# A change to a kernel

A Trainium2 kernel in Tile. Each change is traced through the code before it is run; then its result is given, and at the end why.

## The inputs

The reference program's inputs, by name, type and shape:

~~~text
L0_attn_x: float32 [4, 1024, 128]
L0_attn_W_in: float32 [128, 512]
L0_attn_conv_w: float32 [256, 4]
L0_attn_conv_b: float32 [256]
L0_attn_W_xproj: float32 [256, 40]
L0_attn_W_dt: float32 [8, 256]
L0_attn_b_dt: float32 [256]
L0_attn_A_log: float32 [256, 16]
L0_attn_D: float32 [256]
L0_attn_W_out: float32 [256, 128]
L0_ffn_wg: float32 [128, 8]
L0_ffn_w1: float32 [8, 128, 512]
L0_ffn_b1: float32 [8, 512]
L0_ffn_w2: float32 [8, 512, 128]
L0_ffn_b2: float32 [8, 128]
L1_attn_Wq: float32 [128, 128]
L1_attn_Wk: float32 [128, 128]
L1_attn_Wv: float32 [128, 128]
L1_attn_Wo: float32 [128, 128]
L1_attn_Wf1: float32 [128, 8]
L1_attn_Wf2: float32 [8, 128]
L1_attn_Wg1: float32 [128, 8]
L1_attn_Wg2: float32 [8, 128]
L1_attn_norm_weight: float32 [128]
L1_ffn_phi_w: float32 [2048, 128]
L1_ffn_phi_b: float32 [2048]
L1_ffn_expert_w: float32 [64, 128, 128]
L1_ffn_expert_b: float32 [64, 128]
~~~

## The kernel

This version passes the check below. Parts that the changes do not touch are left out, as marked.

~~~python
from contextlib import ExitStack
from types import SimpleNamespace
import concourse.bass as bass
import concourse.tile as tile
from concourse import mybir
from concourse._compat import with_exitstack
from concourse.masks import make_identity, make_upper_triangular
F32 = mybir.dt.float32
I32 = mybir.dt.int32
BF16 = mybir.dt.bfloat16
AF = mybir.ActivationFunctionType
ALU = mybir.AluOpType
AX = mybir.AxisListType
PSUM = bass.MemoryType.PSUM
DRAM = bass.MemoryType.DRAM
P = 128
B, S, D = 4, 1024, 128
T = B * S
NT = T // P
EPS = 1e-5
E, K, H, CAP = 8, 2, 512, 1024
NHC = H // P
NSLOT = E * CAP
NSB = NSLOT // P
DI, DS, DC, DR = 256, 16, 4, 8
NC = DI // P
XO = (0, 32, 64)
POOL_STATES = frozenset(n for n in range(DS) if n * 6 % DS >= 6)
NE, PS = 64, 32
NS = NE * PS
NSC = NS // P
NH, HD = 16, 8
GO = 32
ENGINES = {
    mybir.EngineType.PE, mybir.EngineType.DVE, mybir.EngineType.Activation,
    mybir.EngineType.Pool,
}
COLS = {}
# ... lines 39 to 49 left out
NCOLS = _n
@with_exitstack
def macaron_kernel(ctx: ExitStack, tc: tile.TileContext, a: dict, out: bass.AP):
    nc = tc.nc
    const = ctx.enter_context(tc.tile_pool(name="const", bufs=1))
    small = ctx.enter_context(tc.tile_pool(name="small", bufs=2))
    dram = ctx.enter_context(tc.tile_pool(name="dram", bufs=1, space=DRAM))
    x = const.tile([P, NT, D], F32, name="x")
    x_in = a["x"].rearrange("b (j p) d -> p (b j) d", p=P)
    for j in range(0, NT, 4):
        nc.sync.dma_start(out=x[:, j : j + 4, :], in_=x_in[:, j : j + 4, :])
    def load(name, shape, pool=const, eng=nc.scalar):
        t = pool.tile(shape, F32, name=name, tag=name)
        eng.dma_start(out=t, in_=a[name])
        return t
    cols = load("cols", [P, NCOLS])
    wg = load("wg", [D, E])
    ident = const.tile([P, P], F32, name="ident")
    make_identity(nc, ident)
    eps_t = const.tile([P, 1], F32, name="eps_t")
    nc.gpsimd.memset(eps_t, EPS)
    half_t = const.tile([P, 1], F32, name="half_t")
    nc.gpsimd.memset(half_t, -0.5)
    y2_d = dram.tile([K * T + NSLOT, D], F32, name="y2_d")
    zero = const.tile([P, 512], F32, name="zero")
    nc.gpsimd.memset(zero, 0.0)
    nc.sync.dma_start(
        out=y2_d[: K * T, :].rearrange("(p r) d -> p (r d)", p=P).rearrange(
            "p (r c) -> p r c", c=512
        ),
        in_=zero.unsqueeze(1).to_broadcast([P, K * T * D // P // 512, 512]),
    )
    def ln_begin(tag):
        return (
            const.tile([P, NT, 2], F32, name=f"mv{tag}"),
            const.tile([P, NT], F32, name=f"rstd{tag}"),
            const.tile([P, NT], F32, name=f"nmr{tag}"),
        )
    def ln_sums(ln, j0, n=4):
        for j in range(j0, j0 + n):
            st = small.tile([P, 6], F32, name="st", bufs=4)
            nc.vector.bn_stats(st, x[:, j, :])
            nc.vector.bn_aggr(ln[0][:, j, :], st)
    def ln_eps(ln, j0, n=4):
        nc.vector.tensor_scalar(
            ln[1][:, j0 : j0 + n], ln[0][:, j0 : j0 + n, 1], EPS, None, ALU.add
        )
    def ln_stats(ln, j0, n=4):
        ln_sums(ln, j0, n)
        ln_eps(ln, j0, n)
    def ln_pow(ln, j0, n=4):
        js = slice(j0, j0 + n)
        nc.gpsimd.tensor_tensor(
            ln[1][:, js], ln[1][:, js], half_t.to_broadcast([P, n]), ALU.pow
        )
    def ln_minus(ln, j0, n=4):
        mv, rstd, nmr = ln
        js = slice(j0, j0 + n)
        nc.vector.scalar_tensor_tensor(
            nmr[:, js], mv[:, js, 0], -1.0, rstd[:, js], ALU.mult, ALU.mult
        )
    def ln_root(ln, j0, n=4):
        ln_pow(ln, j0, n)
        ln_minus(ln, j0, n)
    def ln_group(ln, j0):
        ln_stats(ln, j0)
        ln_root(ln, j0)
    def ln_stats_act(ln, j0, n=4):
        mv, rstd, nmr = ln
        js = slice(j0, j0 + n)
        junk = small.tile([P, D], F32, name="junk")
# ... lines 121 to 130 left out
    def ln_root_pool(ln, j0, n=4):
        _, rstd, nmr = ln
        js = slice(j0, j0 + n)
        nc.gpsimd.tensor_tensor(
            rstd[:, js], rstd[:, js], half_t.to_broadcast([P, n]), ALU.pow
        )
        nc.gpsimd.tensor_tensor(nmr[:, js], nmr[:, js], rstd[:, js], ALU.mult)
# ... lines 138 to 151 left out
    def ln_apply(dst, j, ln):
        _, rstd, nmr = ln
        nc.scalar.activation(
            dst, x[:, j, :], AF.Identity, bias=nmr[:, j : j + 1], scale=rstd[:, j : j + 1]
        )
    def moe_routes(tag, tp):
        xn_d = dram.tile([T, D], F32, name=f"xn_d{tag}")
        def iota(name, shape, pattern, base=0, mult=0, dtype=F32):
            t = tp.tile(shape, dtype, name=name)
            nc.gpsimd.iota(
                t, pattern, base=base, channel_multiplier=mult,
                allow_small_or_imprecise_dtypes=True,
            )
            return t
        tri_f = tp.tile([P, P], F32, name="tri_f")
        make_upper_triangular(nc, tri_f, val=1.0, diag=False)
        tri = tp.tile([P, P], BF16, name="tri")
        nc.gpsimd.tensor_copy(tri, tri_f)
        ones = tp.tile([P, P], BF16, name="ones")
# ... lines 171 to 175 left out
        keep = tp.tile([P, E, K * NT], F32, name="keep")
        nc.gpsimd.memset(keep, 1.0)
        nc.gpsimd.memset(keep[:, :, 0:1], 0.0)
        mask = tp.tile([P, E, 1 + K * NT], BF16, name="mask")
# ... lines 180 to 183 left out
        m = tp.tile([P, K, NT], F32, name="m")
        t1 = tp.tile([P, NT], F32, name="t1")
        end = tp.tile([P, K, NT], F32, name="end")
        sc = tp.tile([P, NT, E], F32, name="sc")
        eq = tp.tile([P, NT, E], F32, name="eq")
        xn_v = xn_d.rearrange("(j p) d -> p j d", p=P)
        lgs = tp.tile([P, NT, E], F32, name="lgs")
        def tiles(j, ln, eng, xp, ps, tag=None):
            xn = xp.tile([P, 4, D], F32, name="xr")
            for i in range(4):
                ln_apply(xn[:, i, :], j + i, ln)
            yield
            pt = ps.tile([P, 4, P], F32, name="pt", tag=tag or "pt")
            for i in range(4):
                nc.tensor.transpose(pt[:, i, :], xn[:, i, :], ident)
            yield
            eng.dma_start(out=xn_v[:, j : j + 4, :], in_=xn)
            xT = xp.tile([P, 4, P], F32, name="xrT")
            nc.scalar.copy(xT, pt)
            yield
            lg = ps.tile([P, 4, E], F32, name="lg", tag=tag or "lg")
            for i in range(4):
                nc.tensor.matmul(lg[:, i, :], xT[:, i, :], wg, start=True, stop=True)
            yield
            nc.scalar.copy(lgs[:, j : j + 4, :], lg)
            yield
        def top_two(j0, w):
            js = slice(j0, j0 + w)
            lg = lgs[:, js, :]
            bc = [P, w, E]
            rev_b = rev.unsqueeze(1).to_broadcast(bc)
            s_, q_ = lg, eq[:, js, :]
            for k in range(K):
                o = 1 + k * NT + js.start
                mk = mask[:, :, o : o + w].rearrange("p e j -> p j e")
                nc.vector.tensor_reduce(m[:, k, js], s_, AX.X, ALU.max)
                nc.vector.tensor_tensor(
                    q_, s_, m[:, k, js].unsqueeze(2).to_broadcast(bc), ALU.is_equal
                )
                nc.vector.tensor_tensor(q_, q_, rev_b, ALU.mult)
                nc.vector.tensor_reduce(t1[:, js], q_, AX.X, ALU.max)
                t1_b = t1[:, js].unsqueeze(2).to_broadcast(bc)
                nc.vector.tensor_tensor(mk, rev_b, t1_b, ALU.is_equal)
                if k + 1 < K:
                    nc.vector.scalar_tensor_tensor(
                        sc[:, js, :], mk, -1e30, s_, ALU.mult, ALU.add
                    )
                    s_ = sc[:, js, :]
                nc.vector.tensor_scalar(
                    end[:, k, js], t1[:, js], -float(CAP), float((E + 1) * CAP),
                    ALU.mult, ALU.add,
                )
        def slots(src, dest, gate):
            with ExitStack() as s1:
                sp = s1.enter_context(tc.tile_pool(name=f"rslot{tag}", bufs=1))
                wk = s1.enter_context(tc.tile_pool(name=f"rwork{tag}", bufs=4))
                ps1 = s1.enter_context(tc.tile_pool(name=f"rps1{tag}", bufs=1, space=PSUM))
                colp = ps1.tile([P, P], F32, name="colp")
                nc.scalar.copy(colp, col)
                C = K * NT
                tot = ps1.tile([P, E * C], F32, name="tot")
                nc.tensor.matmul(tot, ones, mask[:, :, 0:C], start=True, stop=True)
                pre = ps1.tile([P, E * C], F32, name="pre")
                nc.tensor.matmul(pre, tri, mask[:, :, 1:], start=True, stop=True)
                pos = sp.tile([P, E * C], F32, name="pos")
# ... lines 249 to 254 left out
                slot = sp.tile([P, C], F32, name="slot")
# ... lines 256 to 259 left out
                full = sp.tile([P, C], F32, name="full")
                nc.vector.tensor_tensor(full, slot, end_f, ALU.is_ge)
                slot_i = sp.tile([P, C], I32, name="slot_i")
# ... lines 263 to 265 left out
                hl_i = sp.tile([P, 2, C], I32, name="hl_i")
                nc.vector.tensor_scalar(hl_i[:, 0, :], slot_i, P - 1, None, ALU.bitwise_and)
                nc.vector.tensor_scalar(hl_i[:, 1, :], slot_i, 7, None, ALU.logical_shift_right)
                hl = sp.tile([P, 2, C], BF16, name="hl")
                nc.vector.tensor_copy(hl, hl_i)
                inv = ps1.tile([P, 2, NSB], F32, name="inv")
                W = 8
                for c0 in range(0, C, W):
                    cs = slice(c0, c0 + W)
                    lo = wk.tile([P, W, P], BF16, name="lo")
# ... lines 276 to 280 left out
                    hi = wk.tile(hb, BF16, name="hi")
# ... lines 282 to 285 left out
                    hv = wk.tile([P, W, 2, NSB], BF16, name="hv")
# ... lines 287 to 295 left out
                none = sp.tile([P, NSB], F32, name="none")
                nc.vector.tensor_scalar(none, inv[:, 1, :], 0.0, None, ALU.is_equal)
                nc.vector.tensor_tensor(none, none, spare, ALU.mult)
                row = sp.tile([P, NSB], F32, name="row")
# ... lines 300 to 305 left out
                d = sp.tile([P, NT], F32, name="d")
                nc.gpsimd.tensor_tensor(d, m[:, 1, :], m[:, 0, :], ALU.subtract)
                nc.scalar.activation(d, d, AF.Exp)
                g1 = sp.tile([P, NT], F32, name="g1")
# ... lines 310 to 316 left out
    def moe_experts(w1, w2, b2, tag, xn_d, src, dest):
        with ExitStack() as s1:
            gp = s1.enter_context(tc.tile_pool(name=f"gath{tag}", bufs=20))
            wk = s1.enter_context(tc.tile_pool(name=f"ework{tag}", bufs=3))
            ps = s1.enter_context(tc.tile_pool(name=f"eps{tag}", bufs=2, space=PSUM))
            psh = s1.enter_context(tc.tile_pool(name=f"epsh{tag}", bufs=4, space=PSUM))
            NBLK = NSB // 4
            gs, dTs, hTs, eos = {}, {}, {}, {}
            spacer = wk.tile([P, 1], F32, name="spacer")
            def gather(c):
                gs[c] = gp.tile([P, D], F32, name="g")
                nc.gpsimd.indirect_dma_start(
                    out=gs[c], out_offset=None, in_=xn_d,
                    in_offset=bass.IndirectOffsetOnAxis(ap=src[:, c : c + 1], axis=0),
                )
            def scatter(c):
                d = nc.gpsimd.indirect_dma_start(
                    out=y2_d,
                    out_offset=bass.IndirectOffsetOnAxis(ap=dest[:, c : c + 1], axis=0),
                    in_=eos[c // 4][:, c % 4, :], in_offset=None,
                )
                tc.declare_no_dep(d.ins, group=f"rows{tag}", reason="rows of their own")
                tc.add_to_no_dep_group(f"rows{tag}", d.ins)
            def turn(blk):
                pt = ps.tile([P, 4, P], F32, name="pt")
                for i in range(4):
                    nc.tensor.transpose(pt[:, i, :], gs.pop(blk * 4 + i), ident)
                dTs[blk] = wk.tile([P, 4 * P], F32, name="dT")
                nc.vector.tensor_copy(dTs[blk], pt.rearrange("p i q -> p (i q)"))
            def hidden(blk):
                e = blk * 4 * P // CAP
                dT = dTs.pop(blk)
                hT = hTs[blk] = wk.tile([P, NHC, 4 * P], F32, name="hT")
                for hc in range(NHC):
                    ph = psh.tile([P, 4 * P], F32, name="ph")
# ... lines 352 to 358 left out
            def output(blk):
                e = blk * 4 * P // CAP
                hT = hTs.pop(blk)
                po = ps.tile([P, 4, D], F32, name="po")
# ... lines 363 to 368 left out
                eos[blk] = wk.tile([P, 4, D], F32, name="eo", bufs=4)
# ... lines 370 to 372 left out
            AHEAD = 4
# ... lines 374 to 394 left out
    def combine(gate, ln, n=2, tag=None):
        y_v = y2_d[: K * T, :].rearrange("(k j p) d -> p k j d", k=K, p=P)
        ys = {}
        def bring(j, yp):
            if j < NT:
                y = ys[j] = yp.tile([P, K, 4, D], F32, name="y", tag=tag or "y")
                for k in range(K):
                    nc.sync.dma_start(out=y[:, k, :, :], in_=y_v[:, k, j : j + 4, :])
        def second(j, i):
            nc.vector.scalar_tensor_tensor(
                ys[j][:, 1, i, :], ys[j][:, 1, i, :], gate[:, 1, j + i : j + i + 1],
                x[:, j + i, :], ALU.mult, ALU.add,
            )
# ... lines 408 to 436 left out
        return bring, pieces
    def run(pieces):
        for _ in pieces:
            pass
    def mamba_layer(ln, ln_next, first, route, rxp):
        HB = 512
        NJ = HB // P
        bc_d = dram.tile([B, 2, 2, DS, HB], F32, name="bc_d")
        with ExitStack() as s:
            wp = s.enter_context(tc.tile_pool(name="mw", bufs=1))
            xp = s.enter_context(tc.tile_pool(name="mx", bufs=2))
            bp = s.enter_context(tc.tile_pool(name="mb", bufs=2))
            tp = s.enter_context(tc.tile_pool(name="mtmp", bufs=2))
            wk = s.enter_context(tc.tile_pool(name="mwork", bufs=4))
            ps = s.enter_context(tc.tile_pool(name="mps", bufs=1, space=PSUM))
            psb = s.enter_context(tc.tile_pool(name="mpsb", bufs=1, space=PSUM))
            psa = s.enter_context(tc.tile_pool(name="mpsa", bufs=4, space=PSUM))
            psy = s.enter_context(tc.tile_pool(name="mpsy", bufs=1, space=PSUM))
# ... lines 455 to 458 left out
            cw = wp.tile([P, DC, DI], F32, name="cw")
# ... lines 460 to 464 left out
            def col(name, c):
                i = COLS[name].start + c
                return cols[:, i : i + 1]
            A = wp.tile([P, NC * DS], F32, name="A")
            nc.scalar.activation(A, cols[:, COLS["A_log"]], AF.Exp)
            nc.vector.tensor_scalar(A, A, -1.0, None, ALU.mult)
            dg = wp.tile([P, NC, P], F32, name="dg")
            for c in range(NC):
                nc.vector.tensor_scalar(dg[:, c, :], ident, col("D", c), None, ALU.mult)
            xTs = [wp.tile([P, DC - 1 + S], F32, name=f"xT{i}") for i in range(2)]
            for t in xTs:
                nc.gpsimd.memset(t[:, 0 : DC - 1], 0.0)
            def prologue(b, h, r, ps=ps, tag="mm"):
# ... lines 478 to 481 left out
                for i in range(NJ):
                    g = b * (S // P) + h * NJ + i
                    xn = wk.tile([P, D], F32, name="xn")
# ... lines 485 to 488 left out
                pt = ps.tile([P, NJ, P], F32, name="pt", tag=tag)
# ... lines 490 to 494 left out
                zs = bp.tile([P, NC, HB], F32, name="zs", bufs=3)
                uc = bp.tile([P, NC, HB], F32, name="uc")
                pu = None
                for q in range(2 * NC + 1):
# ... lines 499 to 506 left out
                    if q < 2 * NC:
                        pu = ps.tile([P, HB], F32, name="pu", tag=tag)
# ... lines 509 to 524 left out
                dbc = r["dbc"] = bp.tile([XO[2] + DS, HB], F32, name="dbc")
                pp = ps.tile([P, HB], F32, name="pp", tag=tag)
# ... lines 527 to 538 left out
                delta = bp.tile([P, HB, NC], F32, name="delta")
                du = bp.tile([P, HB, NC], F32, name="du")
                e = tp.tile([P, HB, NC], F32, name="e")
                pd = None
                for c in range(NC + 1):
# ... lines 544 to 550 left out
                    if c < NC:
                        pd = ps.tile([P, HB], F32, name="pd", tag=tag)
# ... lines 553 to 558 left out
                w = tp.tile([P, HB, NC], F32, name="w")
                nc.scalar.activation(w, e, AF.Identity, bias=one_t)
                yield
                l = tp.tile([P, HB, NC], F32, name="l")
# ... lines 563 to 573 left out
            one_t = wp.tile([P, 1], F32, name="one_t")
            nc.gpsimd.memset(one_t, 1.0)
            NG = 4
            carry = {}
            def fetch(r, n):
                b, h = r["b"], r["h"]
                if n % NG == 0:
                    r["C", n // NG] = wk.tile([P, NG, HB], F32, name="Cs", bufs=3)
# ... lines 582 to 585 left out
                if n in POOL_STATES:
                    r["B", n] = wk.tile([P, HB], F32, name="Bs")
# ... lines 588 to 590 left out
                else:
                    r["B", n] = psb.tile([P, HB], F32, name="pb")
# ... lines 593 to 598 left out
            def feed(r, n):
                eng = nc.gpsimd if n in POOL_STATES else nc.vector
                dBu = r["dBu", n] = wk.tile([P, HB, NC], F32, name="dBu")
                eng.tensor_tensor(
                    dBu, r["du"], r.pop(("B", n)).unsqueeze(2).to_broadcast([P, HB, NC]),
                    ALU.mult,
                )
            def decay(r, n):
                for c in range(NC):
                    dA = r["dA", n, c] = psa.tile([P, HB], F32, name="dA")
                    nc.scalar.activation(
                        dA, r["delta"][:, :, c], AF.Exp,
                        scale=A[:, c * DS + n : c * DS + n + 1],
                    )
            def scan(r, n):
                b, h = r["b"], r["h"]
                dBu = r.pop(("dBu", n))
                hst = r["h", n] = wk.tile([P, HB, NC], F32, name="hst")
                for c in range(NC):
                    nc.vector.tensor_tensor_scan(
                        hst[:, :, c], r.pop(("dA", n, c)), dBu[:, :, c],
                        0.0 if h == 0 else carry[b][:, c, n : n + 1],
                        ALU.mult, ALU.add,
                    )
            def keep(r, n):
                b = r["b"]
                if r["h"] == 0:
                    if n == 0:
                        carry[b] = xp.tile([P, NC, DS], F32, name="carry")
                    nc.scalar.copy(carry[b][:, :, n], r["h", n][:, HB - 1, :])
            def times_c(r, n):
                hc = r["hc", n] = wk.tile([P, HB, NC], F32, name="hc", bufs=3)
                Cs = r["C", n // NG][:, n % NG, :]
                nc.gpsimd.tensor_tensor(
                    hc, r.pop(("h", n)), Cs.unsqueeze(2).to_broadcast([P, HB, NC]), ALU.mult
                )
            def sums(r, n):
                if n == 0:
                    r["py"] = psy.tile([P, NC, HB], F32, name="py")
# ... lines 638 to 647 left out
            def epilogue(r):
                zs = r["zs"]
                nc.vector.tensor_tensor(zs, zs, r["py"], ALU.mult)
                yield
                yield
                po = ps.tile([P, NJ, D], F32, name="po", tag="mm")
# ... lines 654 to 674 left out
            def at(f, k):
                if 0 <= k < len(units):
                    f(rs[units[k][0]], units[k][1])
            with tc.manual_schedule(engines=ENGINES):
# ... lines 679 to 693 left out
                LEAD = 5
# ... lines 695 to 717 left out
    MAX_B = 8.0
    MAX_N2 = 2.0
    def soft_weights(pool):
        phiN = load("phiT", [D, NS], pool)
        pbc = pool.tile([P, NSC], F32, name="pbc")
        flag = pool.tile([1, 1], I32, name="flag")
        with (
            tc.tile_pool(name="fold", bufs=2) as wk,
            tc.tile_pool(name="foldp", bufs=2, space=PSUM) as ps,
        ):
            pb = wk.tile([NSC, P], F32, name="pb", bufs=1)
            nc.scalar.dma_start(out=pb, in_=a["phib"].rearrange("(c p) -> c p", p=P))
            ones = wk.tile([P, P], F32, name="ones", bufs=1)
            nc.gpsimd.memset(ones, 1.0)
            n2 = wk.tile([P, NS // 512], F32, name="n2", bufs=1)
            for q in range(NS // 512):
                qs = slice(q * 512, (q + 1) * 512)
                sq = wk.tile([P, 512], F32, name="sq")
                nc.scalar.activation(sq, phiN[:, qs], AF.Square)
                pn = ps.tile([P, 512], F32, name="pn")
                nc.tensor.matmul(pn, ones, sq, start=True, stop=True)
                nc.vector.tensor_reduce(n2[:, q : q + 1], pn, AX.X, ALU.max)
                pr = ps.tile([P, 512], F32, name="pr")
# ... lines 741 to 745 left out
            pt = ps.tile([P, 512], F32, name="pt", tag="pn")
            nc.tensor.transpose(pt[:, :NSC], pb, ident[:NSC, :NSC])
            nc.scalar.copy(pbc, pt[:, :NSC])
            ab = wk.tile([P, 1], F32, name="ab", bufs=1)
# ... lines 750 to 753 left out
            pc = ps.tile([P, 512], F32, name="pc", tag="pr")
            nc.tensor.matmul(pc[:, 0:1], ones, ab, start=True, stop=True)
            nm = wk.tile([P, 1], F32, name="nm", bufs=1)
# ... lines 757 to 761 left out
            pb_d = dram.tile([1, NS], F32, name="pb_d")
# ... lines 763 to 765 left out
    def expert_weights(pool):
        ew = load("ew", [D, NE, D], pool)
        eb = pool.tile([P, NSC, D], F32, name="eb")
        for g in range(4):
            nc.scalar.dma_start(
                out=eb[g * PS : (g + 1) * PS, :, :].rearrange("p c d -> p (c d)"),
                in_=a["eb"][g].partition_broadcast(PS),
            )
        return ew, eb
    def group_sum(pool):
        smod = pool.tile([P, 4, PS], F32, name="smod")
        sm0 = pool.tile([P, PS], F32, name="sm0")
        nc.vector.tensor_reduce(
            sm0, ident.rearrange("p (g s) -> p s g", s=PS), AX.X, ALU.add
        )
        nc.vector.tensor_copy(smod, sm0.unsqueeze(1).to_broadcast([P, 4, PS]))
        return smod
    def soft_bounded(phiN, phiM, pbc, ew, eb, tag, ln, first=None, rest=None, after=None, last=False, yp=None):
        TB = 512
        HS = NS // 2
        NG = HS // PS
        NK = 2 * NT
        NQ = NS // 512
        CS = NSC // 2
        NB = T // TB
        out_v = out.rearrange("b (j p) d -> p (b j) d", p=P)
        with ExitStack() as s:
            sp = s.enter_context(tc.tile_pool(name=f"soft{tag}", bufs=1))
            xnp = s.enter_context(tc.tile_pool(name=f"sxn{tag}", bufs=3))
            ep = s.enter_context(tc.tile_pool(name=f"sep{tag}", bufs=3))
            dp = s.enter_context(tc.tile_pool(name=f"sdp{tag}", bufs=4))
            lp = s.enter_context(tc.tile_pool(name=f"slp{tag}", bufs=14))
            wk = s.enter_context(tc.tile_pool(name=f"swk{tag}", bufs=4))
            psl = s.enter_context(tc.tile_pool(name=f"spl{tag}", bufs=2, space=PSUM))
            psm = s.enter_context(tc.tile_pool(name=f"spm{tag}", bufs=4, space=PSUM))
            xT = sp.tile([P, T], F32, name="xT")
            nc.gpsimd.memset(xT[96:P, :], 1.0)
            yt = sp.tile([P, NSC, D], F32, name="yt")
            nmh = sp.tile([P, NT, 2], F32, name="nmh")
            nm = sp.tile([P, NT], F32, name="nm")
            nm_d = dram.tile([1, T], F32, name=f"nm_d{tag}")
            smod = group_sum(sp)
            xns, pts, ls, exs, sms, dms, px = {}, {}, {}, {}, {}, {}, {}
            def norm(j):
                g, i = divmod(j, 4)
                if i == 0:
                    xns[g] = xnp.tile([P, 4, D], F32, name="xn")
                ln_apply(xns[g][:, i, :], j, ln)
            def turn(g):
                pts[g] = psl.tile([P, HS], F32, name="pt", tag="l")
                for i in range(4):
                    nc.tensor.transpose(
                        pts[g][:, i * P : (i + 1) * P], xns[g][:, i, :], ident
                    )
            def take(g):
                nc.scalar.copy(
                    xT[: D - 1, g * TB : (g + 1) * TB], pts.pop(g)[: D - 1, :TB]
                )
            def logits(k):
                j, hf = divmod(k, 2)
                l = ls[k] = psl.tile([P, HS], F32, name="l", tag="l")
                for q in range(2):
                    o = hf * HS + q * 512
                    nc.tensor.matmul(
                        l[:, q * 512 : (q + 1) * 512], xT[:, j * P : (j + 1) * P],
                        phiN[:, o : o + 512], start=True, stop=True,
                    )
                nc.vector.tensor_reduce(nmh[:, j, hf : hf + 1], l, AX.X, ALU.min)
            def expo(k):
                j, hf = divmod(k, 2)
                exs[k] = ep.tile([P, NG, PS], F32, name="ex", tag="e")
                nc.scalar.activation(
                    exs[k].rearrange("p n s -> p (n s)"), ls.pop(k), AF.Exp,
                    bias=nmh[:, j, hf : hf + 1], scale=-1.0,
                )
            def total(k):
                sm = sms[k] = wk.tile([P, NG], F32, name="sm")
                nc.vector.tensor_reduce(sm, exs[k], AX.X, ALU.add)
                nc.vector.reciprocal(sm, sm)
            def weigh(k):
                dms[k] = dp.tile([P, NG, PS], F32, name="dm", tag="d")
                nc.gpsimd.tensor_tensor(
                    dms[k], exs.pop(k), sms.pop(k).unsqueeze(2).to_broadcast([P, NG, PS]),
                    ALU.mult,
                )
            def spread(k):
                j, hf = divmod(k, 2)
                dmf = dms.pop(k).rearrange("p n s -> p (n s)")
                for q in range(2):
                    if j == 0:
                        px[hf * 2 + q] = psm.tile([P, 512], F32, name="px", tag="m")
                    nc.tensor.matmul(
                        px[hf * 2 + q], xns[j // 4][:, j % 4, :],
                        dmf[:, q * 512 : (q + 1) * 512],
                        start=(j == 0), stop=(j == NT - 1),
                    )
            def maxima(j0, n):
                js = slice(j0, j0 + n)
                nc.vector.tensor_reduce(nm[:, js], nmh[:, js, :], AX.X, ALU.min)
                pt = psl.tile([P, HS], F32, name="pt", tag="l")
                nc.tensor.transpose(pt[:n, :P], nm[:, js], ident)
                mr = wk.tile([NT, P], F32, name="mr", bufs=2)
                nc.scalar.copy(mr[:n, :], pt[:n, :P])
                ts = slice(j0 * P, (j0 + n) * P)
                nc.sync.dma_start(
                    out=nm_d[:, ts].rearrange("o (j p) -> (o j) p", p=P), in_=mr[:n, :]
                )
                nc.sync.dma_start(out=xT[D - 1 : D, ts], in_=nm_d[:, ts])
            mids = [{} for _ in range(NQ)]
            def mid_a(q):
                r = mids[q]
                xs = ep.tile([P, 4, P], F32, name="xs", tag="e")
# ... lines 878 to 881 left out
                pt = r["pt"] = psm.tile([P, 4, P], F32, name="pt", tag="m")
                for i in range(4):
                    nc.tensor.transpose(pt[:, i, :], xs[:, i, :], ident)
                mv = wk.tile([P, 4, 2], F32, name="smv")
                for i in range(4):
                    st = small.tile([P, 6], F32, name="st", bufs=4)
                    nc.vector.bn_stats(st, pt[:, i, :])
                    nc.vector.bn_aggr(mv[:, i, :], st)
                rs = r["rs"] = wk.tile([P, 4], F32, name="srs")
                nc.vector.tensor_scalar(rs, mv[:, :, 1], EPS, None, ALU.add)
                nc.gpsimd.tensor_tensor(rs, rs, half_t.to_broadcast([P, 4]), ALU.pow)
                nr = r["nr"] = wk.tile([P, 4], F32, name="snr")
                nc.vector.scalar_tensor_tensor(nr, mv[:, :, 0], -1.0, rs, ALU.mult, ALU.mult)
            def mid_b(q):
                r = mids[q]
                th = dp.tile([P, 4, P], F32, name="th", tag="d")
# ... lines 898 to 902 left out
                pt = psm.tile([P, 4, P], F32, name="pt", tag="m")
                for i in range(4):
                    nc.tensor.transpose(pt[:, i, :], th[:, i, :], ident)
                r["xq"] = dp.tile([P, 4 * P], F32, name="xq", tag="d")
                nc.vector.tensor_copy(r["xq"], pt.rearrange("p i q -> p (i q)"))
            def mid_c(q):
                c = q * 4
                pe = psm.tile([P, 4, D], F32, name="pe", tag="m")
# ... lines 911 to 921 left out
            def clogits(u):
                t, c = divmod(u, CS)
                pl = pls[u] = psl.tile([P, 2, TB], F32, name="pl", tag="l")
                for i in range(2):
                    nc.tensor.matmul(
                        pl[:, i, :], phiM[:, (2 * c + i) * P : (2 * c + i + 1) * P],
                        xT[:, t * TB : (t + 1) * TB], start=True, stop=True,
                    )
            def cexpo(u):
                t, c = divmod(u, CS)
                pl = pls.pop(u)
                L = Ls[u] = lp.tile([P, 2, TB], F32, name="L")
# ... lines 934 to 938 left out
                if c == 1:
                    accs[t] = ep.tile([P, 2, TB], F32, name="acc", tag="e")
# ... lines 941 to 943 left out
                if c == CS - 1:
                    acc = accs[t]
                    accs[t] = dp.tile([P, TB], F32, name="acc1", tag="d")
                    nc.gpsimd.tensor_tensor(accs[t], acc[:, 0, :], acc[:, 1, :], ALU.add)
            def denom(t):
                pd = psm.tile([P, TB], F32, name="pd", tag="m")
                nc.tensor.matmul(
                    pd, smod.rearrange("p g s -> p (g s)"), accs.pop(t), start=True, stop=True
                )
                rds[t] = psm.tile([P, TB], F32, name="rd", tag="m")
                nc.vector.reciprocal(rds[t], pd)
            def cweigh(u):
                t = u // CS
                nc.vector.tensor_tensor(
                    Ls[u], Ls[u], rds[t].unsqueeze(1).to_broadcast([P, 2, TB]), ALU.mult
                )
            def mix(u):
                t, c = divmod(u, CS)
                if c == 0:
                    pys[t] = psm.tile([P, TB], F32, name="py", tag="m")
                L = Ls.pop(u)
# ... lines 965 to 969 left out
                if c == CS - 1:
                    yTs[t] = dp.tile([P, TB], F32, name="yT", tag="d")
                    nc.scalar.copy(yTs[t], pys.pop(t))
            def finish(t):
                po = psm.tile([P, 4, P], F32, name="po", tag="m")
                yT = yTs.pop(t)
                for i in range(4):
                    nc.tensor.transpose(po[:, i, :], yT[:, i * P : (i + 1) * P], ident)
                x4 = x[:, t * 4 : t * 4 + 4, :]
                nc.vector.scalar_tensor_tensor(x4, po, 0.5, x4, ALU.mult, ALU.add)
                if after:
                    after(t * 4)
                if last:
                    nc.sync.dma_start(out=out_v[:, t * 4 : t * 4 + 4, :], in_=x4)
            LAG = 3
            SEAM = 3
            WL, XL = 10, 12
# ... lines 987 to 1040 left out
    def soft_layer(phiT, ew, eb, tag, ln, after=None, last=False):
        with ExitStack() as s:
            sp = s.enter_context(tc.tile_pool(name=f"soft{tag}", bufs=1))
            xT = sp.tile([P, T], F32, name="xT")
            nc.gpsimd.memset(xT[96:P, :], 1.0)
            yt = sp.tile([P, NSC, D], F32, name="yt")
            mp = sp.tile([P, NT, PS], F32, name="mp")
            smod = group_sum(sp)
            with ExitStack() as s1:
                mid = s1.enter_context(tc.tile_pool(name=f"smid{tag}", bufs=1))
                xs = mid.tile([P, NS], F32, name="xs")
                with ExitStack() as s2:
                    d1 = s2.enter_context(tc.tile_pool(name=f"sd{tag}", bufs=3))
                    xnp = s2.enter_context(tc.tile_pool(name=f"sxn{tag}", bufs=3))
                    psx = s2.enter_context(
                        tc.tile_pool(name=f"spsx{tag}", bufs=1, space=PSUM)
                    )
                    ps = s2.enter_context(
                        tc.tile_pool(name=f"sps{tag}", bufs=2, space=PSUM)
                    )
                    px = psx.tile([P, NS], F32, name="px")
                    HS = NS // 2
                    NG = HS // PS
                    bc = [P, NG, PS]
                    for j0 in range(0, NT, 4):
                        xn = xnp.tile([P, 4, D], F32, name="xn")
                        pt = ps.tile([P, HS], F32, name="pt", tag="l")
# ... lines 1068 to 1076 left out
                        for i in range(4):
                            j = j0 + i
                            mh = d1.tile([P, 2, PS], F32, name="mh")
                            for hf in range(2):
                                l = ps.tile([P, HS], F32, name="l", tag="l")
# ... lines 1082 to 1089 left out
                                mx = d1.tile([P, NG], F32, name="mx")
                                nc.vector.tensor_reduce(mx, l3, AX.X, ALU.max)
                                ex = d1.tile([P, NG, PS], F32, name="ex")
# ... lines 1093 to 1099 left out
                                tr = d1.tile([P, NG, PS // 2], F32, name="tr")
# ... lines 1101 to 1106 left out
                                sm = d1.tile([P, NG], F32, name="sm")
                                nc.vector.tensor_reduce(sm, tr[:, :, :w], AX.X, ALU.add)
                                nc.vector.reciprocal(sm, sm)
                                dm = d1.tile([P, NG, PS], F32, name="dm")
# ... lines 1111 to 1129 left out
                ps = s1.enter_context(tc.tile_pool(name=f"smps{tag}", bufs=2, space=PSUM))
                xt = mid.tile([P, NSC, D], F32, name="xt")
                smv = mid.tile([P, NSC, 2], F32, name="smv")
                for c in range(0, NSC, 4):
                    pt = ps.tile([P, 4, P], F32, name="pt")
# ... lines 1135 to 1139 left out
                    for i in range(4):
                        st = small.tile([P, 6], F32, name="st", bufs=4)
                        nc.vector.bn_stats(st, xt[:, c + i, :])
                        nc.vector.bn_aggr(smv[:, c + i, :], st)
                srs = mid.tile([P, NSC], F32, name="srs")
                nc.scalar.activation(srs, smv[:, :, 1], AF.Sqrt, bias=eps_t)
                nc.vector.reciprocal(srs, srs)
                for c in range(0, NSC, 4):
                    pt = ps.tile([P, 4, P], F32, name="pt")
# ... lines 1149 to 1157 left out
                    xq = mid.tile([P, 4 * P], F32, name="xq", bufs=2)
                    nc.vector.tensor_copy(xq, pt.rearrange("p i q -> p (i q)"))
                    pe = ps.tile([P, 4, D], F32, name="pe")
# ... lines 1161 to 1170 left out
            with ExitStack() as s1:
                lp = s1.enter_context(tc.tile_pool(name=f"sl{tag}", bufs=2))
                wk = s1.enter_context(tc.tile_pool(name=f"swk{tag}", bufs=2))
                psl = s1.enter_context(tc.tile_pool(name=f"spl{tag}", bufs=2, space=PSUM))
                psm = s1.enter_context(tc.tile_pool(name=f"spm{tag}", bufs=2, space=PSUM))
                psy = s1.enter_context(tc.tile_pool(name=f"spy{tag}", bufs=2, space=PSUM))
                TB = 512
                out_v = out.rearrange("b (j p) d -> p (b j) d", p=P)
                def logits(t):
                    ts = slice(t * TB, (t + 1) * TB)
                    mr = wk.tile([P, 4, 4, PS], F32, name="mr")
# ... lines 1182 to 1184 left out
                    pm = psm.tile([P, TB], F32, name="pm", tag="m")
# ... lines 1186 to 1191 left out
                    mb = wk.tile([P, TB], F32, name="mb")
                    nc.scalar.copy(mb, pm)
                    L = lp.tile([P, NSC, TB], F32, name="L")
                    acc = wk.tile([P, 2, TB], F32, name="acc")
                    for c in range(0, NSC, 2):
                        pl = psl.tile([P, 2, TB], F32, name="pl")
# ... lines 1198 to 1212 left out
                def mix(t, L, acc):
                    pd = psm.tile([P, TB], F32, name="pd", tag="m")
# ... lines 1215 to 1219 left out
                    rd = psm.tile([P, TB], F32, name="rd", tag="m")
                    nc.vector.reciprocal(rd, pd)
                    py = psy.tile([P, TB], F32, name="py")
# ... lines 1223 to 1232 left out
                    yT = wk.tile([P, TB], F32, name="yT")
                    nc.scalar.copy(yT, py)
                    po = psy.tile([P, 4, P], F32, name="po", tag="py")
# ... lines 1236 to 1250 left out
    def gla_layer(ln, ln_next):
        with ExitStack() as s:
            wp = s.enter_context(tc.tile_pool(name="gw", bufs=1))
            bp = s.enter_context(tc.tile_pool(name="gb", bufs=2))
            wk = s.enter_context(tc.tile_pool(name="gwork", bufs=2))
            ps = s.enter_context(tc.tile_pool(name="gps", bufs=2, space=PSUM))
            psv = s.enter_context(tc.tile_pool(name="gpsv", bufs=2, space=PSUM))
            pso = s.enter_context(tc.tile_pool(name="gpso", bufs=2, space=PSUM))
# ... lines 1259 to 1262 left out
            blk = wp.tile([P, NH, HD], F32, name="blk")
# ... lines 1264 to 1272 left out
            sel = wp.tile([P, 2, 2, NH], F32, name="sel")
# ... lines 1274 to 1276 left out
            bsrc = wp.tile([P, 2, HD // 2, 2, NH], F32, name="bsrc")
# ... lines 1278 to 1283 left out
            spread_w = wp.tile([P, 2, P], F32, name="spread_w")
            ph = ps.tile([P, 4, P], F32, name="ph", tag="mm")
# ... lines 1286 to 1290 left out
            hsel = wp.tile([P, 32], F32, name="hsel")
# ... lines 1292 to 1295 left out
            hq = wp.tile([P, 4, 4, 32], F32, name="hq")
            nc.gpsimd.memset(hq, 0.0)
            hback = wp.tile([P, 4, P], F32, name="hback")
            ph = ps.tile([P, 4, P], F32, name="ph", tag="mm")
# ... lines 1300 to 1306 left out
            HB = 512
            NJ = HB // P
            NV = 2
            steps = [(p, i) for p in range(2) for i in range(0, HD // 2, NV)]
            halves = [(b, h) for b in range(B) for h in range(2)]
            NU = len(steps)
            rs = [{} for _ in halves]
            sts, qss, pvs = {}, {}, {}
            def prologue(u):
                r = rs[u]
                j0 = u * NJ
                pt = ps.tile([P, NJ, P], F32, name="pt", tag="mm")
                for i in range(NJ):
                    g = j0 + i
                    xn = wk.tile([P, D], F32, name="xn", bufs=4)
                    ln_apply(xn, g, ln)
                    nc.tensor.transpose(pt[:, i, :], xn, ident)
                xT = bp.tile([P, HB], F32, name="xT")
                nc.scalar.copy(xT, pt.rearrange("p i q -> p (i q)"))
                yield
                qkv = r["qkv"] = bp.tile([P, 3, HB], F32, name="qkv")
                for i in range(2):
                    pq = ps.tile([P, HB], F32, name="pq", tag="mm")
# ... lines 1330 to 1332 left out
                pq = ps.tile([P, HB], F32, name="pq", tag="mm")
                nc.tensor.matmul(pq, wqkv[:, 2, :], xT, start=True, stop=True)
                nc.scalar.copy(qkv[:, 2, :], pq)
                p1 = ps.tile([P, HB], F32, name="p1", tag="mm")
                nc.tensor.matmul(p1[: GO + HD, :], wfg1, xT, start=True, stop=True)
                lr = bp.tile([GO + HD, HB], F32, name="lr")
                nc.scalar.copy(lr, p1[: GO + HD, :])
                yield
                fg = r["fg"] = bp.tile([P, 2, HB], F32, name="fg", bufs=3)
                for i, o in enumerate((0, GO)):
                    p2 = ps.tile([P, HB], F32, name="p2", tag="mm")
# ... lines 1344 to 1348 left out
            def spread(k):
                p, i0 = steps[k % NU]
                pvs[k] = psv.tile([P, NV, HB], F32, name="pv")
                for i in range(NV):
                    qd = slice((i0 + i) * 32, (i0 + i + 1) * 32)
                    nc.tensor.matmul(
                        pvs[k][:, i, :], spread_w[qd, p, :], rs[k // NU]["qkv"][qd, 2, :],
                        start=True, stop=True,
                    )
            def times_k(k):
                nc.vector.tensor_tensor(
                    pvs[k], pvs[k],
                    rs[k // NU]["qkv"][:, 1, :].unsqueeze(1).to_broadcast([P, NV, HB]),
                    ALU.mult,
                )
            def scan(k):
                r = rs[k // NU]
                kv = pvs.pop(k)
                st = sts[k] = wk.tile([P, NV, HB], F32, name="st", bufs=NU + 2)
                for i in range(NV):
                    nc.vector.tensor_tensor_scan(
                        st[:, i, :], r["fg"][:, 0, :], kv[:, i, :],
                        0.0 if halves[k // NU][1] == 0 else sts[k - NU][:, i, HB - 1 : HB],
                        ALU.mult, ALU.add,
                    )
            def times_q(k):
                qss[k] = wk.tile([P, NV, HB], F32, name="qs", bufs=3)
                nc.gpsimd.tensor_tensor(
                    qss[k], sts[k],
                    rs[k // NU]["qkv"][:, 0, :].unsqueeze(1).to_broadcast([P, NV, HB]),
                    ALU.mult,
                )
            def sums(k):
                r = rs[k // NU]
                p, i0 = steps[k % NU]
                if k % NU == 0:
                    r["po"] = pso.tile([P, HB], F32, name="po")
                qs = qss.pop(k)
                for i in range(NV):
                    nc.tensor.matmul(
                        r["po"][(i0 + i) * 32 : (i0 + i + 1) * 32, :],
                        sel[:, p, :, :].rearrange("e r h -> e (r h)"), qs[:, i, :],
                        start=(p == 0), stop=(p == 1),
                    )
            def epilogue(u):
                r = rs[u]
                og = wk.tile([P, HB], F32, name="og")
# ... lines 1396 to 1398 left out
                sq = wk.tile([P, HB], F32, name="sq")
                nc.scalar.activation(sq, og, AF.Square)
                pm = ps.tile([P, P], F32, name="pm", tag="mm")
# ... lines 1402 to 1406 left out
                rn = wk.tile([P, P], F32, name="rn")
# ... lines 1408 to 1410 left out
                pr = ps.tile([P, HB], F32, name="pr", tag="mm")
# ... lines 1412 to 1417 left out
                py = ps.tile([P, NJ, D], F32, name="py", tag="mm")
# ... lines 1419 to 1426 left out
                if u < 2:
                    ln_stats(ln_next, u * NJ)
                yield
            NK = NU * len(halves)
            with tc.manual_schedule(engines=ENGINES):
                for _ in prologue(0):
                    pass
# ... lines 1434 to 1436 left out
                for k in range(NK + 6):
# ... lines 1438 to 1446 left out
                    if 2 <= k < NK + 2:
                        sums(k - 2)
                    next(ahead, None)
                    if k >= NU + 2 and k % NU == 2:
                        behind = epilogue(k // NU - 1)
                    next(behind, None)
    def moe_weights(pool):
        w1 = load("w1", [D, E, H], pool, nc.sync)
        w2 = load("w2", [P, E, NHC, D], pool, nc.sync)
        b2 = pool.tile([P, E, D], F32, name="b2")
        nc.sync.dma_start(
            out=b2.rearrange("p e d -> p (e d)"), in_=a["b2"].partition_broadcast(P)
        )
        return w1, w2, b2
    lns = [ln_begin(i) for i in range(6)]
    gates = [const.tile([P, K, NT], F32, name=f"gate{i}") for i in range(2)]
    src = const.tile([P, NSB], I32, name="src")
    dest = const.tile([P, NSB], I32, name="dest")
    for j in range(0, NT, 4):
        ln_group(lns[0], j)
    with tc.tile_pool(name="moewa", bufs=1) as wpool:
        weights = moe_weights(wpool)
        with tc.tile_pool(name="rtmpa", bufs=1) as tp:
            route = moe_routes("a", tp)
            with (
                tc.tile_pool(name="rxa", bufs=4) as xp,
                tc.tile_pool(name="rpsa", bufs=2, space=PSUM) as ps,
            ):
                for j in range(0, NT, 4):
                    run(route.tiles(j, lns[0], nc.scalar, xp, ps))
                    if j % 8 == 4:
                        route.top_two(j - 4, 8)
            route.slots(src, dest, gates[0])
        moe_experts(*weights, "a", route.xn_d, src, dest)
    spool = ctx.enter_context(tc.tile_pool(name="softw", bufs=1, side="right"))
    phiN, pbc, flag = soft_weights(spool)
    with tc.tile_pool(name="rtmpb", bufs=1, side="right") as tp:
        route = moe_routes("b", tp)
        with tc.tile_pool(name="rxb", bufs=1) as rxp:
            mamba_layer(lns[1], lns[2], combine(gates[0], lns[1], 4, "hst"), route, rxp)
        wpool = ctx.enter_context(ExitStack())
        weights = moe_weights(wpool.enter_context(tc.tile_pool(name="moewb", bufs=1)))
        route.slots(src, dest, gates[1])
    spool2 = ctx.enter_context(tc.tile_pool(name="softw2", bufs=1, side="right"))
    ew, eb = expert_weights(spool2)
    phiM = spool2.tile([D, NS], F32, name="phiM")
    nc.scalar.copy(phiM, phiN)
    mone = spool2.tile([1, 512], F32, name="mone")
    nc.vector.memset(mone, -1.0)
    nc.sync.dma_start(
        out=phiM[D - 1 : D, :].rearrange("o (r c) -> o r c", c=512),
        in_=mone.unsqueeze(1).to_broadcast([1, NS // 512, 512]),
    )
    moe_experts(*weights, "b", route.xn_d, src, dest)
    wpool.close()
    def behind_soft(soft):
        gla_layer(lns[4], lns[5])
        ln_root(lns[5], 0, 8)
        soft("b", lns[5], rest=lambda j, _: ln_pieces(lns[5], j), last=True)
    def after(j):
        ln_group(lns[4], j)
    bounded = nc.values_load(flag, min_val=0, max_val=1)
    with tc.If(bounded > 0) as cmp:
        def soft(*a_, **k_):
            soft_bounded(phiN, phiM, pbc, ew, eb, *a_, **k_)
        with tc.tile_pool(name="yb", bufs=2) as yp:
            soft("a", lns[3], combine(gates[1], lns[3]), after=after, yp=yp)
        behind_soft(soft)
    with cmp.Else():
        def soft(*a_, **k_):
            rest = k_.pop("rest", None)
            if rest:
                for j in range(8, NT, 4):
                    run(rest(j, None))
            soft_layer(phiN, ew, eb, *a_, **k_)
        nc.scalar.activation(phiN, phiN, AF.Copy, scale=-1.0)
        with tc.tile_pool(name="yc", bufs=2) as yp:
            bring, pieces = combine(gates[1], lns[3])
            bring(0, yp)
            bring(4, yp)
            for j in range(0, NT, 4):
                run(pieces(j, yp))
        soft("a", lns[3], after=after)
        behind_soft(soft)
def kernel(**inputs):
    import numpy as np
    import concourse.bacc as bacc
    from concourse.bass_utils import run_bass_kernel_spmd
    i = {k: np.asarray(v) for k, v in inputs.items()}
    ac = np.ascontiguousarray
    def per_partition(v):
        v = v.reshape((-1, P) + v.shape[1:])
        return np.moveaxis(v, 1, 0).reshape(P, -1)
    def vh(v, axis=0):
        v = np.moveaxis(v, axis, 0)
        v = v.reshape((NH, HD) + v.shape[1:]).swapaxes(0, 1).reshape(v.shape)
        return np.moveaxis(v, 0, axis)
# ... lines 1544 to 1583 left out
    args = {
        n[3:]: nc.dram_tensor(
# ... lines 1586 to 1589 left out
    out = nc.dram_tensor("out", (B, S, D), F32, kind="ExternalOutput").ap()
# ... lines 1591 to 1595 left out
~~~

## The check

Each version is built for the chip and then run in the instruction-level simulator with its race detector on. The run must end, and the outputs must be finite and agree with the reference within bounds. A version can fail by a data race, a semaphore race, a deadlock, NaN or inf, wrong values, a read of memory that it has not written, or a refusal by the build. The simulator fills memory that was never written with NaN and refuses most reads of bytes that still belong to an earlier tile. Tile gives a tile its slot at its first write; tiles of one tag take their slots in the order in which the code first writes them, while other ready work may be reordered; a deadlock over slots is found when the kernel is built.

## Change 1, to the kernel above

~~~diff
--- before.py
+++ after.py
@@ -56,8 +56,6 @@
     dram = ctx.enter_context(tc.tile_pool(name="dram", bufs=1, space=DRAM))
     x = const.tile([P, NT, D], F32, name="x")
     x_in = a["x"].rearrange("b (j p) d -> p (b j) d", p=P)
-    for j in range(0, NT, 4):
-        nc.sync.dma_start(out=x[:, j : j + 4, :], in_=x_in[:, j : j + 4, :])
     def load(name, shape, pool=const, eng=nc.scalar):
         t = pool.tile(shape, F32, name=name, tag=name)
         eng.dma_start(out=t, in_=a[name])
@@ -73,12 +71,13 @@
     y2_d = dram.tile([K * T + NSLOT, D], F32, name="y2_d")
     zero = const.tile([P, 512], F32, name="zero")
     nc.gpsimd.memset(zero, 0.0)
-    nc.sync.dma_start(
-        out=y2_d[: K * T, :].rearrange("(p r) d -> p (r d)", p=P).rearrange(
-            "p (r c) -> p r c", c=512
-        ),
-        in_=zero.unsqueeze(1).to_broadcast([P, K * T * D // P // 512, 512]),
-    )
+    def clear():
+        nc.sync.dma_start(
+            out=y2_d[: K * T, :].rearrange("(p r) d -> p (r d)", p=P).rearrange(
+                "p (r c) -> p r c", c=512
+            ),
+            in_=zero.unsqueeze(1).to_broadcast([P, K * T * D // P // 512, 512]),
+        )
     def ln_begin(tag):
         return (
             const.tile([P, NT, 2], F32, name=f"mv{tag}"),
@@ -1462,20 +1461,34 @@
     gates = [const.tile([P, K, NT], F32, name=f"gate{i}") for i in range(2)]
     src = const.tile([P, NSB], I32, name="src")
     dest = const.tile([P, NSB], I32, name="dest")
-    for j in range(0, NT, 4):
-        ln_group(lns[0], j)
     with tc.tile_pool(name="moewa", bufs=1) as wpool:
-        weights = moe_weights(wpool)
         with tc.tile_pool(name="rtmpa", bufs=1) as tp:
             route = moe_routes("a", tp)
             with (
                 tc.tile_pool(name="rxa", bufs=4) as xp,
                 tc.tile_pool(name="rpsa", bufs=2, space=PSUM) as ps,
             ):
-                for j in range(0, NT, 4):
-                    run(route.tiles(j, lns[0], nc.scalar, xp, ps))
-                    if j % 8 == 4:
-                        route.top_two(j - 4, 8)
+                def front(j):
+                    ln_stats(lns[0], j)
+                    ln_pow(lns[0], j)
+                    yield
+                    ln_minus(lns[0], j)
+                    yield from route.tiles(j, lns[0], nc.sync, xp, ps)
+                with tc.manual_schedule(engines=ENGINES | {mybir.EngineType.SP}):
+                    for j in range(0, NT, 4):
+                        nc.sync.dma_start(out=x[:, j : j + 4, :], in_=x_in[:, j : j + 4, :])
+                    flight = []
+                    for j in range(0, NT + 32, 4):
+                        if j < NT:
+                            flight.append(front(j))
+                        for f in flight:
+                            next(f, None)
+                        if j == NT:
+                            weights = moe_weights(wpool)
+                            clear()
+                        if j == NT + 8:
+                            route.top_two(0, NT - 8)
+                route.top_two(NT - 8, 8)
             route.slots(src, dest, gates[0])
         moe_experts(*weights, "a", route.xn_d, src, dest)
     spool = ctx.enter_context(tc.tile_pool(name="softw", bufs=1, side="right"))
~~~

### Trace

1. The diff, hunk by hunk.
- Hunk 1 removes the eight `nc.sync` loads of `x`. They reappear inside the new block.
- Hunk 2 wraps the zeroing DMA of `y2_d[: K * T]` in `clear()`. The source tile `zero` and its memset stay put.
- Hunk 3 removes the loop of `ln_group(lns[0], j)` and the early `moe_weights(wpool)`. It adds the generator `front(j)` and a `tc.manual_schedule` block that also covers SP. Inside it are the x loads, 16 trips over `flight`, `moe_weights` plus `clear()` at j == 32, and `route.top_two(0, 24)` at j == 40. `route.top_two(24, 8)` follows the block. The `xn_d` stores move from `nc.scalar` to `nc.sync`. Tags touched are `xr`, `xrT` (4 slots each), `pt`, `lg` (2 PSUM slots each), `st` (4 slots), and `w1`, `w2`, `b2` in `moewa`.

2. Stages of `front`. Resume 1 runs `ln_stats` (DVE) and `ln_pow` (Pool). Resume 2 runs `ln_minus` and four `ln_apply`. Resume 3 runs four transposes into `pt`. Resume 4 runs the store of `xn` and the copy to `xT`. Resume 5 runs four matmuls into `lg`. Resume 6 runs `nc.scalar.copy(lgs[:, j : j + 4, :], lg)`. Resume 7 ends it. Group g is appended in trip g and resumed in that same trip, so resume r of group g falls in trip g + r - 1.

3. Does every group finish? `range(0, NT + 32, 4)` has 16 trips, 0 to 15. Group 7 starts in trip 7 and writes its `lgs` in trip 12. Three trips are spare, and `next(f, None)` is harmless on an ended generator. All 32 columns of `lgs` are written.

4. Does `top_two(0, 24)` read `lgs` columns before they are written? It needs groups 0 to 5. j == 40 is trip 10, and group 5 makes resume 6 in trip 5 + 5 = 10. The loop `for f in flight` runs before `if j == NT + 8`, so columns 20 to 23 are written in code order ahead of the reduce, and the dependency is recorded. Had the call come one trip earlier it would have read NaN. The second call takes columns 24 to 31, whose groups 6 and 7 wrote in trips 11 and 12. The two calls cover 0 to 31 once.

5. Shapes for w = 24. `bc` is [128, 24, 8]. The mask slice for k = 0 is columns 1 to 24, and for k = 1 columns 33 to 56. The second call covers 25 to 32 and 57 to 64. The mask has 1 + 64 columns, so all fit. `eq`, `sc`, `m`, `t1` and `end` are sliced by `js` and sized NT. Nothing in `top_two` assumes width 8, operands keep the same number of dimensions, and all its operations are VectorE on SBUF.

6. Who writes what `front` reads? `x` is written by the eight loads, which come before `flight` in the code, so `bn_stats` of group 0 depends on the first load. Nothing between the old and new position reads `x`: the printed part of `moe_routes` only builds constants, with lines 171 to 175 and 180 to 183 left out. `half_t`, `ident` and `wg` are written ahead. `ln_pow` reads `ln[1]`, written by `ln_eps` at the end of `ln_stats`. `ln_minus` reads `mv` and the powered `rstd`. `ln_apply` reads `nmr` and `rstd` in resume 2, after `ln_minus`. Arithmetic is exactly that of `ln_group`.

7. Per-engine order in a middle trip, t = 5, oldest group first. ACT: lgs copy of group 0, `xT` copy of group 2, apply of group 4. PE: matmuls of group 1, transposes of group 3. DVE: `ln_minus` of group 4, stats of group 5. Pool: pow of group 5. SP: store of group 2. Is there a cycle? Apply(4) waits for minus(4), which waits for pow(4) of trip 4. Matmul(1) waits for the `xT` copy of trip 4. Transposes(3) wait for apply(3) of trip 4. Every wait points at earlier code, so a fixed order on each queue equal to code order cannot close a cycle on data.

8. Can slots close a cycle?
- `xr`: group g is first written in trip g+1, last read by the store in trip g+3. Group 4 takes group 0's slot in trip 5; the release needs only trips 2 and 3.
- `xrT`: written in trip g+3, read in g+4; four slots suffice.
- `pt`: written in trip g+2, read in g+3. With two slots, group 2 in trip 4 needs group 0's copy of trip 3.
- `lg`: written g+4, read g+5. Group 2 in trip 6 needs group 0's read of trip 5.
- `st`: each is read by the next instruction on DVE.
Each reuse waits on earlier code. PSUM holds 2 + 2 tiles of one bank, four of eight banks.

9. SP order. The eight x loads come first, then stores of groups 0 to 5 (group 5 in trip 8, ahead of the `if`), then three weight loads, `clear`, then stores of groups 6 and 7. The weight loads wait on no compute. `clear` waits for the memset of `zero`, emitted before the block. Stores of groups 6 and 7 wait for applies in trips 7 and 8, which do not need the weights. No block forms.

10. Moved weights: `w1`, `w2` and `b2` are first written in `moewa` while the inner pools `rtmpa` and `rxa` are open. Could their bytes overlap? `slots` already does this: `none = sp.tile(...)` comes after `wk` tiles, with `sp` opened before `wk`. The pools open together are the same as before, so the space does not grow. `weights` is a local of `macaron_kernel`, assigned in trip 8, before `moe_experts(*weights, ...)`; the pool closes only after that call.

11. Moved clearing. Can `clear` land after a scatter and erase rows? The scatters are in `moe_experts`, later in code, and write `y2_d`. `declare_no_dep` names the group `rowsa`, which only scatters join through `add_to_no_dep_group`. The clear is outside, so the write-after-write edge stays. The Trainium skill says DMAs on different queues are ordered only by a completion semaphore; that edge supplies the wait. Some of `moe_experts` is left out, but the scatter lines are printed.

12. Moved stores of `xn_d`. They are issued from SP instead of ACT. Gathers read `xn_d` from the Pool queue as in_ of `indirect_dma_start`, with no exemption, so the read waits for the stores. The dtype is fp32 on both sides, so no cast is asked of a hardware queue, which the Trainium skill reserves for GpSimd. The `xn` slot is held until the store reads it.

13. Builder items. `ENGINES | {mybir.EngineType.SP}` is a set union; SP is the skill's name for the sync engine. No matmul or activation operand changes. PSUM access is still tracked, with different slots in different banks. The left-out lines of `slots` consume `mask` and `end`, both complete by then.

14. Weighing. No fault was found. The riskiest new access is the reduce over `lgs[:, 0:24, :]` in trip 10, closed by the `for f in flight` loop preceding `if j == NT + 8`. What remains uncertain is the builder's handling of SP in a manual order. A pass is the forecast.

Verdict before the run: it passes the check (chance of passing: 88 in 100).

### Result

The version passed the check.

## Why change 1 passed

A near version read memory that it had not written, or went out of bounds:

~~~text
RuntimeError: Attempt to read data for sbuf tensor lgs_136 (id: 49) accessed memory that's partially uninitialized
~~~

From that version to this one:

~~~diff
--- before.py
+++ after.py
@@ -1487,5 +1487,5 @@
                             weights = moe_weights(wpool)
                             clear()
-                        if j == NT + 4:
+                        if j == NT + 8:
                             route.top_two(0, NT - 8)
                 route.top_two(NT - 8, 8)
~~~

The fragile place is the first `route.top_two(0, NT - 8)`, whose `tensor_reduce` reads `lgs` columns 0 to 23. These are groups 0 to 5, each filled by its own `nc.scalar.copy(lgs[:, j : j + 4, :], lg)`. That copy is the sixth resume of `front`, so group g writes in trip g + 5, counting trips from 0, and group 5 writes in trip 10. `if j == NT + 8` is j = 40, trip 10, and `for f in flight` stands before it in the same trip. The copy therefore precedes the reduce in the code, and the dependency is recorded from that order.

The near version has `if j == NT + 4`, j = 36, trip 9. There group 4 has just made its copy, while group 5 is at its fifth resume, the matmuls into `lg`. Columns 20 to 23 are unwritten and 0 to 19 are written, which fits "partially uninitialized" on `lgs_136`. The two versions differ only in that line. The message names the tensor but not the reader; the reduce is likely the reader, being the first instruction of `top_two` to read `lgs`.

The deciding rule comes from the code and the message: a read is tied only to writes that the code has already issued, so a later write cannot protect it. The second call comes after trip 12, when group 7 has written.

On a chip. No chip run of this version is shown, and a pass in the simulator leaves that open.

The trace in hindsight. The forecast was right. Step 4 decided it, placing group 5's copy and the call both in trip 10 with the loop first. Its aside is false: "it would have read NaN". One trip earlier, the simulator refused the read of `lgs_136` as partially uninitialized. The other counts hold on recount: 16 trips, three spare, slot reuse in step 8, and the SP order in step 9. Step 10 on pool placement and step 13 on SP in the manual order rested partly on assumed builder behaviour. The pass settles both for the build and the simulator only. Step 6 named the left-out lines of `moe_routes` and could vouch only for the printed part. Step 13 stated what the left-out lines of `slots` consume, which the printed code does not show.

To carry over. When staged generators replace a serial loop, compute the trip in which the last group needed by a batched reader makes its final write, and check that the reader is issued after that resume in code order.
